# A change to a kernel

A Trainium2 kernel in Tile. Each change is traced through the code before it is run; then its result is given, and at the end why.

## The inputs

From the reference program:

~~~python
kernel_name = 'mk_cond_resid_d2_seqx_r8_4ef627'
~~~

The reference program's inputs, by name, type and shape:

~~~text
x: float32 [64, 32, 512]
itok_B_0_15: int32 [64]
itok_Bx16_0_63: int32 [64, 16]
itok_B_207_1644: int32 [64]
L0_cond_weights: float32 [16, 32, 32]
L1_cond_Wq: float32 [4096, 512]
L1_cond_Wk: float32 [1024, 512]
L1_cond_Wv: float32 [1024, 512]
L1_cond_Wo: float32 [512, 4096]
L1_cond_q_norm_w: float32 [128]
L1_cond_k_norm_w: float32 [128]
L1_cond_k_cache: float32 [64, 32, 8, 128]
L1_cond_v_cache: float32 [64, 32, 8, 128]
~~~

## The kernel

This version passes the check below. Parts that the changes do not touch are left out, as marked.

~~~python
import math
from collections import defaultdict
from contextlib import ExitStack
import numpy as np
import concourse.bass as bass
import concourse.tile as tile
from concourse import mybir
from concourse.masks import make_identity
from concourse._compat import with_exitstack
F32 = mybir.dt.float32
I32 = mybir.dt.int32
AF = mybir.ActivationFunctionType
ALU = mybir.AluOpType
AX = mybir.AxisListType
PSUM = bass.MemoryType.PSUM
DRAM = bass.MemoryType.DRAM
P = 128
B, S, HID = 64, 32, 512
D, HQ, HK = 128, 32, 8
REP = HQ // HK
PAGES, PSIZE, NPP = 64, 32, 16
L = NPP * PSIZE
LK = L + S
NCOND = 16
BT = P // S
NT = B // BT
NHH = 2
GH = HK // NHH
QH = GH * REP
KC = HID // P
VC = L // P
THETA = 10000.0
EPS = 1e-6
SCALE = 1.0 / math.sqrt(D)
NEG = -1e30
PSLOT = P // PSIZE
TWO_PI = 2.0 * math.pi
# ... lines 38 to 40 left out
ROUND = 12582912.0
PI_IN = 3.1415925
RAW = 3
SLABS = 2
KH = 4
HP = NPP // 2
KEEP = 2
WARM = 10
TRIG = 2
DEN_LOW, DEN_HIGH = 1e-15, 1e15
# ... lines 51 to 71 left out
):
    nc = tc.nc
    HD = D // 2
    const = ctx.enter_context(tc.tile_pool(name="const", bufs=1))
    dram = ctx.enter_context(tc.tile_pool(name="dram", bufs=1, space=DRAM))
# ... lines 77 to 80 left out
    cond_row = const.tile([1, NT, BT], I32, tag="cond", name="cond_row")
    lens_sb = const.tile([P, NT], I32, tag="lens", name="lens_sb")
    freq = const.tile([P, HD], F32, tag="freq", name="freq")
    norm_w = {}
    for name in ("q", "k"):
        norm_w[name] = const.tile([P, D], F32, tag=f"norm_{name}", name=f"norm_{name}")
    pages_sb = const.tile([B, NPP], I32, tag="pages", name="pages_sb")
    part_i = const.tile([P, 1], I32, tag="part_i", name="part_i")
    nc.gpsimd.iota(part_i, pattern=[[0, 1]], base=0, channel_multiplier=1)
    ident = const.tile([P, P], F32, tag="ident", name="ident")
    make_identity(nc, ident)
    row_i = const.tile([P, 1], I32, tag="row_i", name="row_i")
    nc.vector.tensor_scalar(row_i, part_i, S - 1, None, ALU.bitwise_and)
    row = const.tile([P, 1], F32, tag="row", name="row")
    nc.vector.tensor_copy(row, row_i)
    bds = [const.tile([P, P], F32, tag=f"bd{i}", name=f"bd{i}") for i in range(2)]
    for bd in bds:
        nc.vector.memset(bd, 0.0)
    part = const.tile([P, 1], F32, tag="part", name="part")
    nc.vector.tensor_copy(part, part_i)
    valid = const.tile([P, B, VC], F32, tag="valid", name="valid")
    v_row = const.tile([P, B * VC], I32, tag="v_row", name="v_row")
    pos = const.tile([P, NT], F32, tag="pos", name="pos")
    lens_all = const.tile([P, B], F32, tag="lens_all", name="lens_all")
    half_pi = const.tile([P, 1], F32, tag="half_pi", name="half_pi")
    minus_half = const.tile([P, GH], F32, tag="minus_half", name="minus_half")
    rden = const.tile([P, NT * BT, GH], F32, tag="rden", name="rden")
    counts = const.tile([P, NHH], F32, tag="counts", name="counts")
    def positions():
        nc.vector.memset(half_pi, math.pi / 2)
        nc.vector.memset(minus_half, -0.5)
        nc.vector.tensor_copy(pos, lens_sb)
        nc.vector.tensor_scalar(pos, pos, row, None, ALU.add)
# ... lines 114 to 129 left out
    def sines(trig, tmp):
        _, turns, red = (tmp[:, i, :] for i in range(3))
        nc.scalar.activation(trig[:, 1, :, :].rearrange("p t f -> p (t f)"), red, AF.Sin)
        nc.scalar.activation(turns, red, AF.Abs)
        nc.scalar.activation(
            trig[:, 0, :, :].rearrange("p t f -> p (t f)"),
            turns,
            AF.Sin,
            bias=half_pi,
            scale=-1.0,
        )
    def cached_rows(pages_at, lens_at):
        row2 = const.tile([P, 1], F32, tag="row2", name="row2")
        nc.vector.tensor_scalar(row2, row, float(NHH), None, ALU.mult)
        nc.vector.tensor_scalar(
            v_row, pages_at, float(PSIZE * NHH), row2, ALU.mult, ALU.add
        )
        nc.vector.tensor_copy(lens_all, lens_at)
        for c in range(VC):
            key = const.tile([P, 1], F32, tag=f"key{c}", name=f"key{c}")
            nc.vector.tensor_scalar_add(key, part, float(c * P))
            nc.vector.tensor_scalar(valid[:, :, c], lens_all, key, None, ALU.is_gt)
    def other_half(by):
        nc.gpsimd.tensor_scalar(v_row, v_row, by, None, ALU.add)
    x1t_d = [
        dram.tile([P, KC * P], F32, tag=f"x1t_d{t}", name=f"x1t_d{t}") for t in range(NT)
    ]
    acc_d = [dram.tile([P, HID], F32, tag=f"acc_d{t}", name=f"acc_d{t}") for t in range(NT)]
    rot_d = {
        (t, kind): dram.tile([P, 2 * D], F32, tag=f"rot_d{kind}{t}", name=f"rot_d{kind}{t}")
# ... lines 160 to 162 left out
    heads_d = [
        dram.tile([4, P, GH + 1, P], F32, tag=f"heads_d{n}", name=f"heads_d{n}")
        for n in range(NHH * NT)
    ]
    def run(exact):
        with ExitStack() as pools:
            steps_of(exact, pools)
    def steps_of(exact, pools):
        def pool(name, bufs, **kw):
            return pools.enter_context(
                tc.tile_pool(name=f"{name}_{int(exact)}", bufs=bufs, **kw)
            )
# ... lines 175 to 189 left out
        v_ring = wpool.tile(
            [P, 2 * VC, GH, D + 1], F32, tag="v_ring", name=f"v_ring_{uid}"
        )
        def v_of(b):
            return v_ring[:, b % 2 * VC : (b % 2 + 1) * VC]
        vn_bufs = [
            wpool.tile([P, GH, D + 1], F32, tag=f"vn{i}", name=f"vn{i}_{uid}")
            for i in range(2)
        ]
        if exact:
            rows = wpool.tile([P, 4, GH + 1, P], F32, tag="rows", name=f"rows_{uid}")
        q_ring = wpool.tile([P, BT + 1, GH + 1, P], F32, tag="q_ring", name=f"q_ring_{uid}")
        last = {}
        wt = {}
        def load_w(kind, hh, g=0, part=slice(0, 4), eng=nc.sync):
# ... lines 205 to 210 left out
            if part.start == 0:
                wt[kind, hh, g] = wpool.tile(
# ... lines 213 to 221 left out
        def load_parts(which, hh, at):
            if 0 <= at < 2 * len(which):
                kind, g = which[at // 2]
                load_w(kind, hh, g, slice(at % 2 * 2, at % 2 * 2 + 2))
        outputs = [("o", g) for g in range(GH)]
        def conditions(t, kind):
            _, number = nc.values_load_multi_w_load_instructions(
                cond_row[:, t, :],
                engines=[kind],
                min_val=0,
                max_val=NCOND - 1,
                skip_runtime_bounds_check_because="a batch's condition is one of those there are",
            )
            return number
        def load_cond_weights(t, eng=nc.sync, kind=mybir.EngineType.SP):
            number = conditions(t, kind)
            for i in range(BT):
                blk = slice(i * S, (i + 1) * S)
                eng.dma_start(
                    bds[t % 2][blk, blk],
                    w_cond.rearrange("(n s) e -> n s e", s=S)[bass.ds(number[i], 1)].rearrange(
                        "o s e -> (o s) e"
                    ),
                )
        last_k = []
        def page_numbers(b):
            with ExitStack() as order:
                if exact and last_k:
                    order.enter_context(tc.issue_after(last_k[0]))
                _, page = nc.values_load_multi_w_load_instructions(
                    pages_sb[b : b + 1, :],
                    engines=[mybir.EngineType.SP],
                    min_val=0,
                    max_val=PAGES - 1,
                    skip_runtime_bounds_check_because="a block table names pages of the cache",
                )
            return page
        pages_of = {}
        def load_k(hh, b, half):
# ... lines 261 to 263 left out
            k_raw = kv.tile(
# ... lines 265 to 272 left out
        def load_all(hh, b):
            k_raw = kv.tile([P, NPP, GH, PSIZE], F32, tag="k_all", name=f"k_t_{hh}_{b}_{uid}")
# ... lines 275 to 290 left out
        def fetch(n, c, **place):
# ... lines 292 to 295 left out
            raw = work.tile([P, GH, D], F32, name=f"raw_{b}_{c}_{uid}", **place)
# ... lines 297 to 305 left out
        def mask_v(b, c, raw):
            ok = valid[:, b, c : c + 1]
            nc.scalar.activation(v_of(b)[:, c, :, 0:D], raw, AF.Copy, scale=ok)
        def mask_ones(b):
            nc.gpsimd.tensor_copy(
                v_of(b)[:, :, :, D], valid[:, b, :].unsqueeze(2).to_broadcast([P, VC, GH])
            )
        class Step:
            def __init__(self, n):
                self.n, self.hh, self.t = n, n // NT, n % NT
                self.name = f"{n}_{uid}"
                self.pair, self.rows, self.rot = None, {}, {}
        def x1_a(st):
            tag, bufs = "acc", 2 if exact else 1
            if st.n and not exact:
                tag, bufs = "sums", 2
            st.acc = work.tile([P, HID], F32, tag=tag, name=f"acc_{st.name}", bufs=bufs)
            src = acc_d[st.t] if st.hh else x[st.t * P : (st.t + 1) * P, :]
            nc.sync.dma_start(st.acc, src)
        def x1_t(st):
            if st.hh:
                st.x1t = work.tile([P, KC, P], F32, tag="x1t", name=f"x1t_{st.name}", bufs=1)
                nc.sync.dma_start(st.x1t.rearrange("p c q -> p (c q)"), x1t_d[st.t])
        def x1_c(st):
            if st.hh:
                return
            pm = ps_p.tile([P, 512], F32, tag="pp", name=f"pmix_{st.name}")
            nc.tensor.matmul(pm, bds[st.t % 2], st.acc, start=True, stop=True)
            nc.vector.tensor_tensor(st.acc, pm, st.acc, ALU.add)
        def x1_b(st):
            if st.hh:
                return
            pm = ps_p.tile([P, KC, P], F32, tag="pp", name=f"px1t_{st.name}")
            for c in range(KC):
                nc.tensor.transpose(pm[:, c, :], st.acc[:, c * P : (c + 1) * P], ident)
            if st.pair is None:
                st.x1t = work.tile(
# ... lines 343 to 345 left out
            if st.n or exact:
                kept.append(lambda: keep_x1t(st, nc.sync))
        def keep_x1t(st, eng):
            eng.dma_start(x1t_d[st.t], st.x1t.rearrange("p c q -> p (c q)"))
        def keep_x1(st, eng=nc.sync):
            eng.dma_start(acc_d[st.t], st.acc)
        trigs = {}
        def new_trig(t0):
            trig = spare.get(("trig", t0))
            if trig is None:
                trig = work.tile(
                    [P, 2, TRIG, HD], F32, tag="trig", name=f"trig{t0}_{uid}", bufs=1
                )
            trigs[t0 // TRIG] = trig
            return trigs[t0 // TRIG]
        def rot_tile(st, kind):
            table = work.tile([P, 2, 2, HD], F32, tag="rot", name=f"rot_{kind}_{st.name}", bufs=4)
            st.rot[kind] = table
            return table
        def rot_tables(st, kinds=("q", "k")):
            trig = trigs[st.t // TRIG]
            c, s = trig[:, 0, st.t % TRIG, :], trig[:, 1, st.t % TRIG, :]
            for kind in kinds:
                w, table = norm_w[kind], rot_tile(st, kind)
                w1, w2 = w[:, 0:HD], w[:, HD:D]
                nc.gpsimd.tensor_tensor(table[:, 0, 0, :], w1, c, ALU.mult)
                nc.gpsimd.tensor_tensor(table[:, 0, 1, :], w2, c, ALU.mult)
                nc.vector.scalar_tensor_tensor(
                    table[:, 1, 0, :], w2, -1.0, s, ALU.mult, ALU.mult
                )
                nc.gpsimd.tensor_tensor(table[:, 1, 1, :], w1, s, ALU.mult)
        def keep_rot(st, kind, eng=nc.sync):
            eng.dma_start(rot_d[st.t, kind], st.rot[kind].rearrange("p a e f -> p (a e f)"))
        def load_rot(st, kind):
            nc.sync.dma_start(rot_tile(st, kind).rearrange("p a e f -> p (a e f)"), rot_d[st.t, kind])
        def project(st, w, name):
            pp = ps_p.tile([P, 512], F32, tag="pp", name=name)
            for c in range(KC):
                nc.tensor.matmul(
                    pp, st.x1t[:, c, :], w[:, c, :], start=(c == 0), stop=(c == KC - 1)
                )
            return pp
        def squares(pp, name):
            sq = work.tile([P, 4, D], F32, tag="w2", name=f"sq_{name}", bufs=1)
            ms = small.tile([P, 4], F32, tag="ms", name=f"ms_{name}")
# ... lines 391 to 398 left out
            rs = small.tile([P, 4], F32, tag="rs", name=f"rs_{name}")
# ... lines 400 to 402 left out
        def norm_rope(st, pp, name, kind, rs, to=None):
            cw, sw = st.rot[kind][:, 0], st.rot[kind][:, 1]
            p4 = pp.rearrange("p (h e f) -> p h e f", h=4, e=2)
            r = work.tile([P, 4, 2, HD], F32, tag="w1", name=f"rope_{name}", bufs=1)
# ... lines 407 to 412 left out
            u = work.tile([P, 4, 2, HD], F32, tag="w2", name=f"ropeu_{name}", bufs=1)
# ... lines 414 to 422 left out
            def scaled():
                nc.vector.tensor_tensor(
                    rd if to is None else to,
                    rd,
                    rs.unsqueeze(2).to_broadcast([P, 4, D]),
                    ALU.mult,
                )
                return rd
            return scaled
        def transposed(rd, name):
            pt = ps_p.tile([P, 4, P], F32, tag="pp", name=f"pt_{name}")
            for h in range(4):
                nc.tensor.transpose(pt[:, h, :], rd[:, h, :], ident)
            return pt
        def columns(st, bt):
            return q_ring[:, bt if exact else (st.n * BT + bt) % (BT + 1)]
        kept, in_slots = [], []
        def turn_rows(st, i, rd):
            part = work.tile([P, 4, P], F32, tag="slab", name=f"rows{i}_{st.name}", bufs=SLABS)
            nc.vector.transpose(
                part.rearrange("p k (h s) -> p h k s", h=4),
                rd.rearrange("p h (k d) -> p h k d", k=4),
            )
            nc.gpsimd.dma_start(heads_d[st.n][:, :, i, :].rearrange("k p c -> p k c"), part)
        def spread(st, bt):
            src = heads_d[st.n].rearrange("k (b d) i c -> b k d (i c)", b=BT)[bt]
            to = columns(st, bt).rearrange("p i c -> p (i c)")
            for k in range(4):
                nc.sync.dma_start(to[k * S : (k + 1) * S], src[k])
        def by_tensor(st):
            return st.n < 2 or exact
        EARLY = {0: "z", 1: "u2", 2: "sums"}
        outputs_due, squared = [], []
        def finish(st, i, pp, name, kind):
            outputs_due.append((st, i, pp, name, kind))
            while outputs_due and (st.pair is None or not in_slots):
                square_next()
                norm_next()
                norm_end()
        def square_next():
            if outputs_due and not squared:
                _, _, pp, name, _ = outputs_due[0]
                squared.append(squares(pp, name))
        begun = []
        def norm_next():
            if squared:
                st, i, pp, name, kind = outputs_due.pop(0)
                begun.append(normed(st, i, pp, name, kind, squared.pop()))
        def norm_end():
            if begun:
                begun.pop()()
        def normed(st, i, pp, name, kind, rs):
# ... lines 475 to 479 left out
            else:
                tag = EARLY.get(i, "slab")
                to = work.tile(
# ... lines 483 to 490 left out
        def to_columns(st, i, copy=nc.scalar.copy):
            pt = transposed(st.rows[i], f"{i}_{st.name}")
            p4 = pt.rearrange("p h (b s) -> p b h s", b=BT)
            first = 0 if exact else st.n * BT % (BT + 1)
            n = min(BT, BT + 1 - first)
            to = q_ring[:, :, i, :].rearrange("p b (h s) -> p b h s", h=4)
            copy(to[:, first : first + n], p4[:, 0:n])
            if n < BT:
                copy(to[:, 0 : BT - n], p4[:, n:BT])
        def k_a(st):
            name = f"k_{st.name}"
            finish(st, GH, project(st, wt["k", st.hh, 0], f"pp_{name}"), name, "k")
        def k_b(st):
            to_columns(st, GH)
        def v_a(st):
            v_copy(st, v_product(st))
        def v_product(st):
            return project(st, wt["v", st.hh, 0], f"pp_v_{st.name}")
        def new_v(st):
            st.vn = vn_bufs[st.n % 2]
            return st.vn[:, :, 0:D]
        def v_copy(st, pp):
            nc.scalar.copy(new_v(st), pp.rearrange("p (g d) -> p g d", g=GH))
        def q_a(st, g):
            name = f"q_{st.name}_{g}"
            finish(st, g, project(st, wt["q", st.hh, g], f"pp_{name}"), name, "q")
        def q_b(st, g):
            to_columns(st, g)
        SETS = [(("q", 0), ("q", 1)), (("q", 2), ("q", 3)), (("k", 0), ("v", 0))]
        A11, A12, A21, A22, S1, S2, S4 = range(7)
        S3 = A21
        class Pair:
            def __init__(self, m):
                self.both = steps[2 * m], steps[2 * m + 1]
                self.hh, self.name = self.both[0].hh, f"{m}_{uid}"
                for st in self.both:
                    st.pair = self
        def pair_x(pair):
            pair.x = early.rearrange("p (i c q) -> p i c q", i=7, c=2)
            for i, st in enumerate(pair.both):
                st.x1t = pair.x[:, 2 * i : 2 * i + 2].rearrange("p a c q -> p (a c) q")
        def load_x(st):
            nc.sync.dma_start(st.x1t.rearrange("p c q -> p (c q)"), x1t_d[st.t])
        def sums_x(pair, which=(0, 1)):
            a = lambda i: pair.x[:, i].rearrange("p c q -> p (c q)")
            if 0 in which:
                nc.vector.tensor_tensor(a(S1), a(A21), a(A22), ALU.add)
                nc.vector.tensor_tensor(a(S2), a(S1), a(A11), ALU.subtract)
            if 1 in which:
                nc.vector.tensor_tensor(a(S4), a(A12), a(S2), ALU.subtract)
                nc.vector.tensor_tensor(a(S3), a(A11), a(A21), ALU.subtract)
        def halves(hh, k):
            w0, w1 = (wt[kind, hh, g] for kind, g in SETS[k])
            flat = lambda w, i: w[:, 2 * i : 2 * i + 2, :].rearrange("p c e -> p (c e)")
            return flat(w0, 0), flat(w0, 1), flat(w1, 0), flat(w1, 1)
        def sums_tile(name):
            return work.tile([P, 2 * 512], F32, tag="sums", name=name, bufs=2)
        def shift_w(hh, k):
            b11, _, b12, _ = halves(hh, k)
            nc.vector.tensor_tensor(b12, b12, b11, ALU.subtract)
        def products(pair, k):
# ... lines 552 to 556 left out
            def product(bank, i, by, start=False):
                for c in range(2):
                    nc.tensor.matmul(
                        bank,
                        pair.x[:, i, c, :],
                        by[:, c * 512 : (c + 1) * 512],
                        start=start and c == 0,
                        stop=c == 1,
                        skip_group_check=not start,
                    )
            def bank(what):
                return ps_p.tile([P, 512], F32, tag="pp", name=f"{what}_{name}")
            def temp(what):
                return work.tile([P, 512], F32, tag=what, name=f"{what}_{name}", bufs=1)
            def add(to, a, b):
                nc.vector.tensor_tensor(to, a, b, ALU.add)
            def done(st, e, src):
                kind, g = e
                finish(st, g if kind == "q" else GH, src, f"{kind}{g}_{st.name}", kind)
            p4 = lambda a: a.rearrange("p (g d) -> p g d", g=GH)
            values_too = e1[0] == "v"
            t = {}
            def t2():
                t[2] = sums_tile(f"t2_{name}")
                nc.vector.tensor_tensor(t[2], w(B22), w(T1), ALU.subtract)
            def t3():
                t[3] = sums_tile(f"t3_{name}")
                nc.vector.tensor_tensor(t[3], t[2], w(B11), ALU.subtract)
            def t4():
                nc.vector.tensor_tensor(t[2], w(B21), t[2], ALU.subtract)
            def p1():
                t["a"] = bank("pa")
                product(t["a"], A11, w(B11), True)
                t["z"] = temp("z")
                nc.scalar.copy(t["z"], t["a"])
            def p2():
                product(t["a"], A12, w(B21))
                done(s0, e0, t["a"])
            def p6():
                t["b"] = bank("pb")
                product(t["b"], S2, t[2], True)
                t["u2"] = temp("u2")
                add(t["u2"], t["b"], t["z"])
            def p5():
                t["c"] = bank("pc")
                product(t["c"], S1, w(T1), True)
                if values_too:
                    add(new_v(s1), p4(t["u3"]), p4(t["c"]))
                else:
                    t["u3"] = temp("u3")
                    add(t["u3"], t["c"], t["z"])
            def p3():
                product(t["c"], S4, w(B22))
                if values_too:
                    add(new_v(s0), p4(t["u2"]), p4(t["c"]))
                else:
                    add(t["u2"], t["c"], t["u2"])
                    done(s0, e1, t["u2"])
            def p7():
                product(t["b"], S3, t[3])
                if values_too:
                    t["u3"] = temp("u3")
                    add(t["u3"], t["b"], t["z"])
                else:
                    add(t["u3"], t["b"], t["u3"])
                    done(s1, e1, t["u3"])
            def p4_last():
                product(t["b"], A22, t[2])
                add(t["z"], t["b"], t["z"])
                done(s1, e0, t["z"])
            return {
                "t2": t2, "t3": t3, "t4": t4, "1": p1, "2": p2, "3": p3,
                "4": p4_last, "5": p5, "6": p6, "7": p7,
            }
        def out_proj(st, part, halfway=None):
            if part.start == 0:
                st.po = ps_p.tile([P, HID], F32, tag="pp", name=f"pout_{st.name}")
# ... lines 634 to 643 left out
            if part.stop == QH:
                nc.vector.tensor_tensor(st.acc, st.po, st.acc, ALU.add)
                if exact or st is steps[-1]:
                    store(st)
        def store(st):
            nc.sync.dma_start(
                out[st.t * P : (st.t + 1) * P, :] if st.hh else acc_d[st.t], st.acc
            )
        def reload(st):
            st.acc = work.tile([P, HID], F32, tag="acc", name=f"res_{st.name}", bufs=1)
            nc.sync.dma_start(st.acc, acc_d[st.t])
        def new_ot(st):
            st.ot = act.tile([P, QH, P], F32, tag="ot", name=f"ot_{st.name}", bufs=1)
        class Batch:
            def __init__(self, st, bt):
                self.st, self.bt = st, bt
                self.n = st.n * BT + bt
                self.name = f"{st.name}_{bt}"
                self.b = st.t * BT + bt
                self.k_raw, self.k, self.pr = [], {}, {}
                if exact:
                    self.k_raw = load_all(st.hh, self.b)
                self.v_t = v_of(self.b)
            def load_half(self):
                self.k_raw.append(load_k(self.st.hh, self.b, len(self.k_raw)))
            def fill(self, c):
                mask_v(self.b, c, raws.pop((self.n, c)))
                if c == 0:
                    mask_ones(self.b)
        def part_of(j):
            return j // 2 * 2, j % 2
        def queries(ba, g):
            return columns(ba.st, ba.bt)[:, g, :]
        def head_keys(ba, j, eng=None):
            k = spare.get(("kh", ba.n, j))
            if k is None:
                k = work.tile([P, L], F32, tag="kh", name=f"kh_{ba.name}_{j}", bufs=KH)
            g, half = part_of(j)
            to = k.rearrange("p (i j r) -> p i j r", i=2, r=PSIZE)
            src = ba.k_raw[half][:, :, g : g + 2, :].rearrange("p j i r -> p i j r")
            if eng is nc.scalar:
                nc.scalar.copy(to, src)
            else:
                nc.vector.tensor_copy(to, src)
            ba.k[j] = k.rearrange("p (i c k) -> p i c k", i=2, k=P)
        def scores(ba, j):
            g, _ = part_of(j)
            ps = ps_s.tile([P, 2, 2, P], F32, tag="ps", name=f"ps_{ba.name}_{j}")
# ... lines 692 to 701 left out
            if pr is None:
                pr = work.tile([P, VC * P], F32, tag="pr", name=f"pr_{ba.name}_{j}", bufs=2)
# ... lines 704 to 706 left out
        def new_scores(st):
            ps = ps_p.tile([P, GH, P], F32, tag="pp", name=f"psn_{st.name}")
# ... lines 709 to 718 left out
            st.pn = work.tile([P, GH, P], F32, tag="pn", name=f"pn_{st.name}", bufs=1)
            nc.scalar.activation(st.pn, ps, AF.Exp, scale=SCALE)
        def new_values(st, g0):
            if g0 == 0:
                st.nv = work.tile(
                    [P, BT, GH, D + 1], F32, tag="nv", name=f"nv_{st.name}", bufs=1
                )
            pv = [
                ps_p.tile([P, 2, D + 1], F32, tag="pp", name=f"pnv_{st.name}_{g0}_{bt}")
# ... lines 728 to 741 left out
        def values(ba, j):
            g, half = part_of(j)
            if half == 0:
                ba.po = ps_o.tile([P, 2, D + 1], F32, tag="po", name=f"po_{ba.name}_{j}")
# ... lines 746 to 767 left out
        def turn(ba, heads=slice(0, GH)):
            nc.vector.transpose(
                ba.st.ot[
                    :, heads.start * REP : heads.stop * REP, ba.bt * S : (ba.bt + 1) * S
                ].rearrange("p (g j) s -> p g j s", j=REP),
                ba.st.nv[:, ba.bt, heads, 0:D].rearrange("p g (j d) -> p g j d", d=S),
            )
        def exact_batch(ba, key_no):
            st, bt = ba.st, ba.bt
            vn_b = kv.tile([S, GH, D + 1], F32, tag="vn_b", name=f"vn_b_{ba.name}")
            nc.scalar.dma_start(vn_b, st.vn[bt * S : (bt + 1) * S, :, :])
            mask = kv.tile([P, LK], F32, tag="mask", name=f"mask_{ba.name}")
# ... lines 780 to 782 left out
            for g in range(GH):
                name = f"{ba.name}_{g}"
                q = queries(ba, g)
                ps = ps_s.tile([P, LK], F32, tag="ps", name=f"ps_{name}")
# ... lines 787 to 796 left out
                p = work.tile([P, LK], F32, tag="sm", name=f"sm_{name}")
                nm = small.tile([P, 1], F32, tag="nm", name=f"nm_{name}")
# ... lines 799 to 801 left out
                den = small.tile([P, 1], F32, tag="den", name=f"den_{name}")
                nc.scalar.activation(p, p, AF.Exp, bias=nm, scale=-1.0, accum_out=den)
                rd = small.tile([P, 1], F32, tag="rd", name=f"rd_{name}")
                nc.vector.reciprocal(rd, den)
                nc.vector.tensor_scalar(p, p, rd, None, ALU.mult)
                pt = ps_t.tile([P, VC, P], F32, tag="pt", name=f"ppt_{name}")
                for c in range(VC):
                    nc.tensor.transpose(pt[:, c, :], p[:, c * P : (c + 1) * P], ident)
                po = ps_o.tile([P, 2, P], F32, tag="po", name=f"po_{name}")
                nc.tensor.transpose(po[0:S, 1, :], p[:, L:LK], ident)
                pts = work.tile([P, VC + 1, P], F32, tag="pts", name=f"pts_{name}")
# ... lines 813 to 826 left out
        spare = {}
        steps = [Step(n) for n in range(NHH * NT)]
        if not exact:
            nc.scalar.dma_start(cond_row, cond.rearrange("(i s) t -> s t i", s=S)[0:1])
# ... lines 831 to 833 left out
        if exact:
            nc.gpsimd.memset(vn_bufs[0], 0.0)
            nc.gpsimd.memset(vn_bufs[1], 0.0)
            key_no = wpool.tile([P, LK], F32, tag="key_no", name="key_no")
            key_no_i = work.tile([P, LK], I32, tag="sm", name="key_no_i")
# ... lines 839 to 841 left out
            for st in steps:
                if st.t == 0:
                    load_w("k", st.hh)
                    load_w("v", st.hh)
                    for g in range(GH):
                        load_w("q", st.hh, g)
                        load_w("o", st.hh, g)
                if not st.hh:
                    load_cond_weights(st.t)
                x1_a(st)
                x1_t(st)
                x1_c(st)
                x1_b(st)
                if st.t % TRIG == 0:
                    tmp = work.tile([P, 3, TRIG * HD], F32, tag="w1", name=f"ang_{st.name}", bufs=1)
                    reduced(st.t, tmp)
                    sines(new_trig(st.t), tmp)
                rot_tables(st)
                k_a(st)
                k_b(st)
                v_a(st)
                for g in range(GH):
                    q_a(st, g)
                    q_b(st, g)
                new_ot(st)
                for bt in range(BT):
                    exact_batch(Batch(st, bt), key_no)
                out_proj(st, slice(0, QH))
            return
        first, second = steps[0:2]
        x1_a(first)
        w_all = work.tile([S, NCOND, S], F32, tag="pr", name="w_all", bufs=2)
        nc.sync.dma_start(w_all, w_cond.rearrange("(n s) e -> s n e", s=S))
        load_w("q", 0, 0)
        load_w("q", 0, 1)
        nc.scalar.dma_start(lens_sb, lens)
        nc.scalar.dma_start(freq, inv_freq.partition_broadcast(P))
        load_w("k", 0, eng=nc.gpsimd)
        early = work.tile([P, 7 * 2 * P], F32, tag="x", name="early", bufs=1)
        spare["kh", 0, GH - 1], spare["pr", 0, 2] = early[:, 0:512], early[:, 512:1024]
        spare["trig", TRIG] = early[:, 1024:1280].rearrange("p (a t f) -> p a t f", a=2, t=TRIG)
        pages_at = early[:, 1280 : 1280 + B * VC].bitcast(I32)
        nc.scalar.dma_start(pages_at, pages_v)
        lens_at = early[:, 1280 + B * VC : 1280 + B * VC + B].bitcast(I32)
        nc.scalar.dma_start(lens_at, lens_row.partition_broadcast(P))
        load_w("q", 0, 2, eng=nc.gpsimd)
        batch = Batch(first, 0)
        batch.load_half()
        batch.load_half()
        load_w("v", 0)
        x1_a(second)
        def keep_warm(n):
            warm = ps_p.tile([P, P], F32, tag="pp", name="warm")
            for _ in range(n):
                nc.tensor.matmul(warm, ident, ident, start=True, stop=True)
        keep_warm(WARM)
        number = conditions(0, mybir.EngineType.DVE)
        for i in range(BT):
            blk = slice(i * S, (i + 1) * S)
            nc.vector.tensor_copy(
                bds[0][blk, blk], w_all[:, bass.ds(number[i], 1), :].rearrange("p o e -> p (o e)")
            )
        x1_c(first)
        load_cond_weights(1)
        load_w("q", 0, 3)
        later = Batch(first, 1)
        later.load_half()
        later.load_half()
        positions()
        trig = work.tile([P, 3, TRIG * HD], F32, tag="w1", name="trig0", bufs=1)
        reduced(0, trig)
        sines(new_trig(0), trig)
        keep_warm(4)
        x1_b(first)
        keep_warm(3)
        rot_tables(first)
        nc.vector.memset(vn_bufs[0][:, :, D : D + 1], 1.0)
        nc.vector.memset(vn_bufs[1][:, :, D : D + 1], 1.0)
        cached_rows(pages_at, lens_at)
        trig = work.tile([P, 3, TRIG * HD], F32, tag="w1", name="trig1", bufs=1)
        reduced(TRIG, trig)
        q_a(first, 0)
        sines(new_trig(TRIG), trig)
        table = small.tile([P, 1], F32, tag="rs", name="table")
        nc.scalar.activation(table, half_pi, AF.Exp)
        fetch(0, 0)
        fetch(0, 1)
        k_a(first)
        fetch(0, 2)
        keep_x1t(first, nc.gpsimd)
        for kind in "qk":
            keep_rot(first, kind, nc.gpsimd)
        q_a(first, 1)
        fetch(0, RAW, tag="pn", bufs=1)
        q_b(first, 0)
        head_keys(batch, 0, nc.scalar)
        head_keys(batch, 1, nc.scalar)
        q_a(first, 2)
        k_b(first)
        head_keys(batch, 2, nc.scalar)
        head_keys(batch, 3, nc.scalar)
        for part in (0, 1, 2):
            load_parts(outputs, 0, part)
        after = Batch(first, 2)
        after.load_half()
        after.load_half()
        new = v_product(first)
        q_b(first, 1)
        scores(batch, 0)
        for c in (0, 1):
            batch.fill(c)
            fetch(1, c)
        v_copy(first, new)
        x1_c(second)
        batch.fill(2)
        fetch(1, 2)
        batch.fill(3)
        scores(batch, 1)
        values(batch, 0)
        q_a(first, 3)
        q_b(first, 2)
        x1_b(second)
        keep_x1(second, nc.gpsimd)
        head_keys(later, 0, nc.scalar)
        head_keys(later, 1, nc.scalar)
        rot_tables(second)
        k_a(second)
        q_b(first, 3)
        scores(batch, 2)
        scores(batch, 3)
        new_scores(first)
        scores(later, 0)
        new_values(first, 0)
        values(batch, 1)
        values(batch, 2)
        new_values(first, 2)
        for c in range(VC):
            later.fill(c)
            fetch(1 + (c + RAW) // VC, (c + RAW) % VC)
        head_keys(later, 2)
        head_keys(later, 3)
        in_slots.append(True)
        pairs = [Pair(m) for m in range(2, NHH * NT // 2)]
        for pair in pairs:
            pair_x(pair)
        plan, ahead = defaultdict(list), defaultdict(list)
        def at(n, slot, *work_of):
            plan[n, slot].extend(work_of)
        def classic(st, n, v_at):
            at(n, 2, lambda: rot_tables(st))
            at(n, 3, lambda: k_a(st))
            for kind in "qk":
                at(n, 3, lambda kind=kind: keep_rot(st, kind, nc.gpsimd))
            for g in range(GH):
                at(n, 4 + g, lambda g=g: q_a(st, g))
            at(n, v_at, lambda: v_a(st))
        def input_of(st, n, load, weights, mix, turned_at):
            at(weights[0], weights[1], lambda: load_cond_weights(st.t))
            if load:
                at(load[0], load[1], lambda: x1_a(st))
            at(n, mix, lambda: x1_c(st))
            at(n, turned_at, lambda: x1_b(st), lambda: kept.append(lambda: keep_x1(st)))
        def set_of(pair, k, n, slots):
            pieces = products(pair, k)
            for slot, names in slots.items():
                for name in names.split():
                    at(n, slot, pieces[name])
        def spread_of(st, n, slots):
            for bt, slot in enumerate(slots):
                at(n, slot, lambda bt=bt: spread(st, bt))
        def angles_of(m, n, slot):
            def angles():
                tmp = work.tile([P, 3, TRIG * HD], F32, tag="w1", name=f"ang{m}", bufs=1)
                reduced(m * TRIG, tmp)
                sines(new_trig(m * TRIG), tmp)
            at(n, slot, angles)
        def tables_of(pair, kind, n, slot):
            for i, st in enumerate(pair.both):
                if st.hh:
                    at(n, slot, lambda st=st: load_rot(st, kind))
                else:
                    at(n, slot + i, lambda st=st: rot_tables(st, kind))
                    at(n, slot + i, lambda st=st: keep_rot(st, kind, nc.gpsimd))
        by_vector = nc.vector.tensor_copy
        for kind in "qk":
            at(0, 5, lambda kind=kind: keep_rot(second, kind))
        for g in range(GH):
            at(0, 4 + g, lambda g=g: q_a(second, g))
        at(0, 12, lambda: to_columns(second, GH), lambda: to_columns(second, 0, by_vector))
        at(0, 13, lambda: v_a(second), lambda: to_columns(second, 1, by_vector))
        at(
            0,
            14,
            lambda: to_columns(second, 2, by_vector),
            lambda: to_columns(second, 3, by_vector),
        )
        input_of(steps[2], 0, (-1, 0), (-1, 0), 14, 15)
        classic(steps[2], 1, 13)
        input_of(steps[3], 1, (1, 11), (1, 6), 14, 15)
        classic(steps[3], 2, 8)
        spread_of(steps[2], 1, (11, 12, 13, 14))
        spread_of(steps[3], 2, (11, 12, 13, 14))
        for pair in pairs:
            s0, s1 = pair.both
            n = s0.n - 2
            if n == 2:
                input_of(s0, 2, (1, 15), (1, 15), 4, 5)
                input_of(s1, 2, None, (2, 2), 6, 7)
                ahead[2, 1].append(lambda st=s1: x1_a(st))
                at(2, 8, lambda: shift_w(0, 0))
                at(2, 9, lambda pair=pair: sums_x(pair))
                angles_of(2, 1, 9)
                tables_of(pair, "q", 2, 8)
                tables_of(pair, "k", 3, 2)
                set_of(pair, 0, 2, {9: "t2", 10: "1", 11: "6 2 t3", 12: "5 t4", 13: "3 7", 14: "4"})
                at(3, 1, lambda: shift_w(0, 1))
                set_of(pair, 1, 3, {2: "t2", 3: "1 6 t3", 4: "2 5 t4", 5: "3", 6: "7", 7: "4"})
                at(3, 6, lambda: shift_w(0, 2))
                set_of(
                    pair, 2, 3,
                    {8: "t2 1", 9: "2 t3", 10: "6 t4", 11: "7", 12: "4", 13: "5", 14: "3"},
                )
                spread_of(s0, 3, (12, 12, 13, 13))
            else:
                at(n, 2, lambda pair=pair: sums_x(pair, (0,)))
                at(n, 3, lambda pair=pair: sums_x(pair, (1,)))
                if pair.hh:
                    at(n - 1, 7, lambda st=s0: load_x(st))
                    at(n - 1, 10, lambda st=s1: load_x(st))
                    tables_of(pair, "q", n - 1, 6)
                    tables_of(pair, "k", n, 7)
                else:
                    late = int(n == 4)
                    m = (n - 1, 12) if late else (n - 1, 9)
                    input_of(s0, n - 1, m, (n - 1, 6), 11 + 3 * late, 13 + 2 * late)
                    input_of(s1, n - 1, m, (n - 1, 7), 12 + 2 * late, 14 + late)
                    angles_of(s0.n // 2, n - 1, 4)
                    if late:
                        tables_of(pair, "q", n, 1)
                        tables_of(pair, "k", n, 4)
                    else:
                        tables_of(pair, "q", n - 1, 6)
                        tables_of(pair, "k", n, 11)
                if s0.n == NT:
                    at(n, 1, lambda: shift_w(1, 0))
                    at(n, 8, lambda: shift_w(1, 1))
                    at(n + 1, 3, lambda: shift_w(1, 2))
                set_of(
                    pair, 0, n,
                    {3: "t2 1", 4: "2", 5: "6", 6: "5 t3", 7: "3 t4", 8: "7", 9: "4"},
                )
                set_of(
                    pair, 1, n,
                    {10: "t2", 11: "1", 12: "6 2 t3", 13: "5 t4", 14: "7 3", 15: "4"},
                )
                set_of(
                    pair, 2, n + 1,
                    {4: "t2 1", 5: "2 t3", 6: "6 t4", 7: "7", 8: "4", 11: "5", 13: "3"},
                )
                spread_of(s0, n + 1, (10, 10, 11))
                ahead[n + 1, BT - 1].append(lambda st=s0: spread(st, BT - 1))
            spread_of(s1, n + 2, (3, 5, 8))
            ahead[n + 2, BT - 1].append(lambda st=s1: spread(st, BT - 1))
        for j in range(4):
            g, i = j // 2, j % 2
            at(NT - 4, 10 + j, lambda g=g, i=i: load_parts([("q", g)], 1, i))
            at(NT - 3, j, lambda g=g, i=i: load_parts([("q", 2 + g)], 1, i))
            kind = "kv"[g]
            at(NT - 2, 2 * j, lambda kind=kind, i=i: load_parts([(kind, 0)], 1, i))
        def count(hh):
            rd = rden.rearrange("p n g -> p (n g)")
            good = work.tile([P, NT * BT * GH], F32, tag="w1", name=f"good{hh}", bufs=1)
            nc.vector.tensor_scalar(good, rd, DEN_LOW, None, ALU.is_ge)
            nc.vector.scalar_tensor_tensor(good, rd, DEN_HIGH, good, ALU.is_le, ALU.mult)
            nc.vector.tensor_reduce(counts[:, hh : hh + 1], good, AX.X, ALU.add)
        stores, copied = [], 2 * GH
        valued, turned = (batch, GH - 1), [batch]
        new_ot(first)
        batches = {0: batch, 1: later, 2: after}
        unfilled = [(n, c) for n in range(2, NHH * NT * BT) for c in range(VC)]
        def batch_of(n):
            if n not in batches:
                batches[n] = Batch(steps[n // BT], n % BT)
            return batches[n]
        def next_values():
            n, c = unfilled.pop(0)
            batches[n].fill(c)
            n, c = n + (c + RAW) // VC, (c + RAW) % VC
            if n < NHH * NT * BT:
                fetch(n, c)
        x1_a(steps[2])
        load_cond_weights(2)
        for part in (3, 4, 5):
            load_parts(outputs, 0, part)
        norm_slots = [range(1, 16)] * 4 + [(5, 8, 9, 10, 14, 15), (1, 3, 7, 10)]
        classic_parts = {1: (8, 9), 2: (8, 9), 3: (6, 7)}
        def out_parts(n, slot):
            if n in classic_parts:
                where = [slot for slot in classic_parts[n] for _ in range(4)]
            else:
                where = range(3, 11) if n else ()
            return [e for e, at_slot in enumerate(where) if at_slot == slot]
        second_outputs = {
            (0, 8): (0,),
            (0, 10): (1, 2),
            (0, 12): (3,),
            (0, 14): (4,),
            (1, 1): (5,),
            (1, 2): (6,),
            (1, 3): (7,),
        }
        for st in steps:
            for bt in range(0 if st.n else 1, BT):
                this = batches[st.n * BT + bt]
                for piece in ahead.get((st.n, bt), ()):
                    piece()
                for g in range(GH):
                    slot = bt * GH + g
                    if st.n or slot > GH:
                        scores(this, g)
                    while copied <= min(this.n * GH + g + KH, NHH * NT * BT * GH - 1):
                        head_keys(batches[copied // GH], copied % GH)
                        copied += 1
                    if g < 2 and this.n + 2 < NHH * NT * BT:
                        batch_of(this.n + 2).load_half()
                    if slot in norm_slots[min(st.n, 4 + st.n % 2)]:
                        norm_next()
                    if slot == 0:
                        new_scores(st)
                    if slot == 1:
                        new_values(st, 0)
                    if slot < GH and valued is not None:
                        values(*valued)
                    if slot == 2:
                        new_values(st, 2)
                    while stores and stores[0][0] <= st.n * BT * GH + slot:
                        stores.pop(0)[1]()
                    for piece in plan.get((st.n, slot), ()):
                        piece()
                    norm_end()
                    stores += [(st.n * BT * GH + slot + KEEP, keep) for keep in kept]
                    kept.clear()
                    if slot == 3 and st.n > 1:
                        reload(steps[st.n - 1])
                    for part in out_parts(st.n, slot):
                        out_proj(steps[st.n - 1], slice(2 * part, 2 * part + 2))
                    if slot == 10:
                        if st.n:
                            new_ot(st)
                        for ba in turned:
                            turn(ba)
                        turned = []
                    if slot == 13 and st.n:
                        store(steps[st.n - 1])
                    if slot == 1 and st.n == NT:
                        count(0)
                    if st.n == 1 and slot in (4, 5):
                        load_parts(outputs, 0, slot + 2)
                    for part in second_outputs.get((st.n - NT, slot), ()):
                        load_parts(outputs, 1, part)
                    if slot == 14 and st is steps[-1]:
                        reload(st)
                    if unfilled and unfilled[0] <= ((this.n + 1, g - 1) if g else (this.n, VC)):
                        next_values()
                    if slot >= GH and valued is not None:
                        values(*valued)
                    valued = this, g
                    if slot == 0 or slot == 13:
                        for ba in turned:
                            turn(ba)
                        turned = []
                    nn, ns = divmod(st.n * BT * GH + slot + 1, BT * GH)
                    if nn < NHH * NT and ns in norm_slots[min(nn, 4 + nn % 2)]:
                        square_next()
                turned.append(this)
                del batches[this.n]
        turn(turned[0], slice(0, 2))
        values(*valued)
        turn(turned[0], slice(2, GH))
        def in_range():
            count(NHH - 1)
            ones = small.tile([P, 1], F32, tag="rs", name="ones")
            nc.vector.memset(ones, 1.0)
            total = small.tile([P, 1], F32, tag="ms", name="total")
            nc.vector.tensor_reduce(total, counts, AX.X, ALU.add)
            pc = ps_p.tile([1, 1], F32, tag="pp", name="pcount")
            nc.tensor.matmul(pc, total, ones, start=True, stop=True)
            nc.vector.tensor_scalar(
                redo, pc, float(P * NHH * NT * BT * GH), None, ALU.not_equal
            )
        out_proj(steps[-1], slice(0, QH), in_range)
        opening.close()
    redo = const.tile([1, 1], I32, tag="redo", name="redo")
    run(False)
    whole.close()
    again = nc.values_load(redo[0:1, 0:1])
    with tc.If(again > 0):
        run(True)
def _laid_out(i):
    c = np.ascontiguousarray
    by_token = lambda a: c(np.repeat(a, S).reshape(NT, P).T)
    bt = i["itok_Bx16_0_63"]
    return {
        "x": c(i["x"]).reshape(B * S, HID),
        "cond": by_token(i["itok_B_0_15"]),
        "lens": by_token(i["itok_B_207_1644"]),
        "lens_row": c(i["itok_B_207_1644"]).reshape(1, B),
        "pages": c(bt),
        "pages_v": c(np.repeat(bt.reshape(B * VC, PSLOT), PSIZE, axis=1).T),
        "w_cond": c(i["L0_cond_weights"]).reshape(NCOND * S, S),
        "wq": c(i["L1_cond_Wq"].T),
        "wk": c(i["L1_cond_Wk"].T),
        "wv": c(i["L1_cond_Wv"].T),
        "wo": c(i["L1_cond_Wo"].T),
        "qn_w": c(i["L1_cond_q_norm_w"]).reshape(1, D),
        "kn_w": c(i["L1_cond_k_norm_w"]).reshape(1, D),
        "kt": c(
# ... lines 1259 to 1265 left out
def kernel(**inputs):
# ... lines 1267 to 1270 left out
    for name, a in _laid_out({k: np.asarray(v) for k, v in inputs.items()}).items():
        arrays[f"in_{name}_dram"] = a
        args.append(
            nc.dram_tensor(
# ... lines 1275 to 1277 left out
    args.append(nc.dram_tensor("out_0_dram", (B * S, HID), F32, kind="ExternalOutput").ap())
# ... lines 1279 to 1283 left out
~~~

## The check

Each version is built for the chip and then run in the instruction-level simulator with its race detector on. The run must end, and the outputs must be finite and agree with the reference within bounds. A version can fail by a data race, a semaphore race, a deadlock, NaN or inf, wrong values, a read of memory that it has not written, or a refusal by the build. The simulator fills memory that was never written with NaN and refuses most reads of bytes that still belong to an earlier tile. Tile gives a tile its slot at its first write; tiles of one tag take their slots in the order in which the code first writes them, while other ready work may be reordered; a deadlock over slots is found when the kernel is built.

## Change 1, to the kernel above

~~~diff
--- before.py
+++ after.py
@@ -1039,8 +1039,9 @@
         classic(steps[2], 1, 13)
         input_of(steps[3], 1, (1, 11), (1, 6), 14, 15)
         classic(steps[3], 2, 8)
-        spread_of(steps[2], 1, (11, 12, 13, 14))
-        spread_of(steps[3], 2, (11, 12, 13, 14))
+        for st in steps[2:4]:
+            spread_of(st, st.n - 1, (9, 10, 11))
+            ahead[st.n - 1, BT - 1].append(lambda st=st: spread(st, BT - 1))
         for pair in pairs:
             s0, s1 = pair.both
             n = s0.n - 2
@@ -1055,7 +1056,7 @@
                 tables_of(pair, "k", 3, 2)
                 set_of(pair, 0, 2, {9: "t2", 10: "1", 11: "6 2 t3", 12: "5 t4", 13: "3 7", 14: "4"})
                 at(3, 1, lambda: shift_w(0, 1))
-                set_of(pair, 1, 3, {2: "t2", 3: "1 6 t3", 4: "2 5 t4", 5: "3", 6: "7", 7: "4"})
+                set_of(pair, 1, 3, {2: "t2", 3: "1 t3", 4: "2 6 t4", 5: "5", 6: "7 3", 7: "4"})
                 at(3, 6, lambda: shift_w(0, 2))
                 set_of(
                     pair, 2, 3,
~~~

### Trace

1. The diff, in order.
   - Hunk 1: spreads of `steps[2]` and `steps[3]` move from slots 11-14 of steps 1 and 2 to slots 9, 10, 11, with `bt` 3 in `ahead[st.n - 1, 3]`. It touches `q_ring`, `heads_d[2]`, `heads_d[3]`, the sync queue and the name `st`.
   - Hunk 2: set 1 of the first pair becomes `t2 | 1 t3 | 2 6 t4 | 5 | 7 3 | 4` over slots 2-7 of step 3. It touches tags `z`, `u2`, `u3`, `sums` and the `pp` banks.

2. Names. `steps[2:4]` has n = 2, 3, so the trips use steps 1 and 2, as before. `spread_of` takes `st` as a parameter and `lambda st=st` binds it, so rebinding the outer `st` alters no closure. `ahead` is a defaultdict, and (1,3) and (2,3) are reached through `ahead.get((st.n, bt))`. Four spreads per step remain.

3. Are all rows of `heads_d` written before slot 9? For `steps[2]`, `classic(steps[2], 1, 13)` puts `k_a` at slot 3 and `q_a` at 4-7. `pairs` begins at steps 4 and 5, so `st.pair is None` here and `finish` drains at once. All five outputs are issued by slot 7. `steps[3]` has the same slots in step 2. The body of `normed` is partly unprinted; as the moment that it issues the rows, only the drain is visible. Tile then orders the DRAM read after the write.

4. Does a spread overwrite a live column? `columns` uses `(n*4+bt) % 5`.
   - Step 1 works on batches 4-7 in columns 4, 0, 1, 2.
   - Batch 8 goes to column 3 at slot 9; batch 3 has finished.
   - Batch 9 goes to column 4 at slot 10; batch 4 was scored in slots 0-3.
   - Batch 10 goes to column 0 at slot 11; batch 5 was scored in slots 4-7.
   - Batch 11 goes to column 1 before slot 12; batch 6 ends with `scores(this, g)` at slot 11.
   - Step 2 works on batches 8-11 in columns 3, 4, 0, 1. Batch 12 takes 2, 13 takes 3, 14 takes 4 and 15 takes 0 after batch 10's slot 11.
   `new_scores` is called at slot 0, before all of these. Every overwrite follows the old readers in the code, and Tile orders the conflict.

5. Is set 1's arithmetic intact? `p6` reads `t[2]` in slot 4 before `t4` rewrites it, and `t3` reads it in slot 3. Bank b receives 6, then 7, then 4, as before. Bank c receives 5, then 3. `p5` makes `u3` in slot 5 before `p7` reads it in 6. `p3` reads c and `u2`, which `p7` leaves alone, so swapping 3 and 7 changes no value.

6. PSUM slots. Before, a, b and c overlap in slot 4. Now a and b are live in slot 4. Then a's norm is called at the start of slot 5, ahead of c's first write. In slot 6, `p3` is traced before `out_proj` starts `st.po`. The demand does not rise, though the pool's size is unprinted.

7. The output queue changes. In step 3, `norm_slots` is 1-15, one output per slot. The previous set's z is normed at slot 1.
   - Output a arrives at 4 and is normed at 5.
   - `u3` and `u2` both arrive at 6; they are normed at 7 and 8.
   - z arrives at 7, is squared at the end of 8 and normed at 9.
   Set 2 has `8: "t2 1"`, so `p1` writes a new `z` with `bufs=1` at slot 8, before the old z's readers in code order. Previously z was normed at the start of slot 8.

8. Is that a slot cycle? The new `nc.scalar.copy(t["z"], t["a"])` must be held until the old z is released. The old z's readers are `squares` and `norm_rope`, which need tags `w2`, `w1`, `ms` and `rs`. Their preceding holders belong to the norm of `u2`, whose visible inputs come from set 1. Neither needs the new z or set 2's bank. Reordering may therefore issue them while the copy waits. `p2` of set 2 waits behind the copy, and its output is normed only at 10. The unprinted parts of `normed` hide the output tag, but reading z into `r` and `u` precedes the output write. The printed lines show a stall rather than a cycle.

9. Later readers. Set 2 takes `u2` at 10 and `u3` at 11, after norms at 8 and 7. `spread_of(s0, 3, (12, 12, 13, 13))` needs `q3` from slot 8 and `k` from slot 10; both come earlier. The `sums` tiles of set 1 have last uses at slots 6 and 7, ahead of set 2's first at 8.

10. Weighing: columns, sums and queue order hold. The riskiest access is the new `z` at slot 8 against its late norm; the independent inputs of `squares` and `norm_rope` close it. A slot deadlock is the remaining doubt. The forecast is a pass.

Verdict before the run: it passes the check (chance of passing: 77 in 100).

### Result

The version deadlocked.

~~~text
DeadlockException: Deadlock detected!
Tile k_t_0_17_0_x0_3890 (needed by I-3891, InstDMACopy from kernel.py::268) is waiting for a slot of tag 'k_t' of pool 'kv_0' (bufs=4); all of that tag's slots are held by k_t_0_15_0_x0_3428, k_t_0_15_1_x0_3487, k_t_0_16_0_x0_3686, k_t_0_16_1_x0_3742.
Tile z_2_2_x0_3706 (needed by I-3707, InstTensorCopy from kernel.py::591) is waiting for a slot of tag 'z' of pool 'work_0' (bufs=1); all of that tag's slots are held by z_1_2_x0_3375.
Tile raw_15_2_x0_3713 (needed by I-3716, InstDMACopy from kernel.py::297) is waiting for a slot of tag 'raw' of pool 'work_0' (bufs=3); all of that tag's slots are held by raw_14_3_x0_3513, raw_15_0_x0_3561, raw_15_1_x0_3626.
If the tiles on a line above must be live at the same time, raise bufs= for their tag or give some of them another tag.
  line 1280, in kernel: with tile.TileContext(nc) as tc:
~~~

## Trying a fix

Step 7's order is the fault; step 8 wrongly excused it. `z_2_2`, written by set 2's `p1` in slot 8, waits for `z_1_2`, the tag's one slot. Putting `7 3` in slot 6 brings two outputs there, normed at 7 and 8, so set 1's z is squared after slot 8's pieces and normed at 9. `batches[n].fill(c)` for batch 14, chunk 3, also follows `nc.scalar.copy(t["z"], t["a"])` in code; that ScalarE mask would free `raw_14_3` for `raw_15_2`. The squares likely need ScalarE behind the held copy too, closing the cycle. The `k_t` line is a likely consequence. The repair must put `p1` after slot 9's `norm_next`. Moving only `1` there keeps both new schedules; `p2` stays in slot 9.

~~~diff
--- before.py
+++ after.py
@@ -1061,5 +1061,5 @@
                 set_of(
                     pair, 2, 3,
-                    {8: "t2 1", 9: "2 t3", 10: "6 t4", 11: "7", 12: "4", 13: "5", 14: "3"},
+                    {8: "t2", 9: "1 2 t3", 10: "6 t4", 11: "7", 12: "4", 13: "5", 14: "3"},
                 )
                 spread_of(s0, 3, (12, 12, 13, 13))
~~~

Set 1's z is now squared and begun in `norm_next` before the new copy, the relation that held in slot 8 before the change. Slots 10 to 14 stay put; `p1` still precedes `p2` and its bank opens later, so PSUM demand should not rise. The `u2` and `u3` norms precede their next writers. The remaining risk is a second deadlock hidden by this one, or an unprinted reader of z; the earlier spreads look sound. A pass is likely. Chance of passing: 88 in 100.

The patched version passed the check.

The pass bears out the cause: with `1` in slot 9, the old `z` is squared and begun before the copy. The ScalarE return edge remains a guess, since most of `squares` is left out. The patch cures the fault for the check, though the patched version was not run on a chip. It gives up the slot between `p1` and `p2` of set 2. Moving `3` to slot 5, after `5`, would by the printed order also norm the old `z` at the start of slot 8. That is untried, but it makes the try's "The repair must put `p1` after slot 9's `norm_next`" too strong.

## Why change 1 failed

One rule behind the case, beside the likely hold of the squares behind the copy on ScalarE, is Tile's: a tile takes its slot at its first write, and tiles of one tag are first written in code order. With `bufs=1`, the old holder's readers must be able to run while that write waits. Before the change, set 1 delivered one output per slot, so the last norm began ahead of slot 8's pieces.

On a chip. The build stops while the instructions are being ordered, so no program exists and nothing reaches a chip.

The trace in hindsight. Step 7 found the inversion. Step 8 then dismissed it: "Reordering may therefore issue them while the copy waits." That reordering may happen was treated as a guarantee that it would, and step 10 repeated this when it said that the independent inputs "close it". The printed loop already showed the danger: `norm_next()`, then the pieces, then `square_next()`, so slot 8 traces `p1` before `squares` on the old `z`.

Step 8 also said that the unprinted parts hide the output tag. The line `tag = EARLY.get(i, "slab")` is printed, but the condition of its branch is not. If set 1's outputs took that branch, `("q", 2)` would get `sums`, a case that step 9's account of the `sums` tiles did not consider. The message does not blame `sums`.

The suspicion about the moved spreads closed rightly: the patched version keeps that hunk and passes.

To carry over. When a change moves producers feeding a one-per-slot queue, recount when each queued tile is last read; with `bufs=1`, where the engine has to issue its instructions in the order written, a new first write traced ahead of the old tile's readers on that engine should be counted as a likely slot deadlock, not excused because the scheduler may reorder.
